# A change to a kernel

A Trainium2 kernel in raw Bass. Each change is traced through the code before it is run; then its result is given, and at the end why.

## The inputs

From the reference program:

~~~python
kernel_name = 'mk_recurrent_d2_jaxref_r8_bc4d9f'
~~~

The reference program's inputs, by name, type and shape:

~~~text
L0_attn_x: float32 [16, 256, 128]
L0_attn_gamma: float32 [128]
L0_attn_w_q: float32 [128, 1024]
L0_attn_w_kv: float32 [128, 2048]
L0_attn_null_kv: float32 [16, 4, 64]
L0_attn_q_scale: float32 [64]
L0_attn_k_scale: float32 [64]
L0_attn_w_out: float32 [1024, 128]
L0_ffn_gate_W: float32 [128, 8]
L0_ffn_gate_b: float32 [8]
L0_ffn_W1: float32 [8, 128, 512]
L0_ffn_b1: float32 [8, 512]
L0_ffn_W2: float32 [8, 512, 128]
L0_ffn_b2: float32 [8, 128]
L1_attn_Wq: float32 [128, 128]
L1_attn_Wk: float32 [128, 128]
L1_attn_Wv: float32 [128, 128]
L1_attn_Wfc: float32 [128, 128]
L1_attn_bfc: float32 [128]
L1_attn_gamma: float32 [128]
L1_attn_beta: float32 [128]
L1_ffn_Wg: float32 [128, 8]
L1_ffn_W1: float32 [8, 128, 512]
L1_ffn_b1: float32 [8, 512]
L1_ffn_W2: float32 [8, 512, 128]
L1_ffn_b2: float32 [8, 128]
~~~

## The kernel

This version passes the check below. Parts that the changes do not touch are left out, as marked.

~~~python
import concourse.bass as bass
from concourse import mybir
from contextlib import ExitStack
F32, I32 = mybir.dt.float32, mybir.dt.int32
ACT, ALU, AX = mybir.ActivationFunctionType, mybir.AluOpType, mybir.AxisListType
NB, N, D = 16, 256, 128
P = 128
T = NB * N
NT = T // P
H, DH = 16, 64
HC = H // 2
NNULL = 2
E, DFF = 8, 512
FC = DFF // P
BLK = 256
# ... lines 16 to 27 left out
ROW = D + 1
# ... lines 29 to 34 left out
NPAIR = H // 2
NU, NQ = 12, 8
# ... lines 37 to 47 left out
def step_uses(b, g, part):
    more = min(2, NB - 1 - b) if isinstance(b, int) else 2
    extra = None
    if isinstance(b, int) and b >= FB + 2:
        extra = {(1, 1): ("xt", "wt"), (3, 1): ("lg", "fold")}.get((g, part))
# ... lines 53 to 60 stand in the diff
for _b in range(NB):
# ... lines 62 to 64 left out
UNITS = [(0, 0), (0, 1), (0, 2), (0, 3), (1, 0), (1, 1), (1, 2), (1, 3), (0, 4), (0, 5), (1, 4), (1, 5)]
def block_kernel(nc, a):
    xe = (nc.dram_tensor("expert_rows0", (NBLK0 * BLK, ROW), F32).ap(), nc.dram_tensor("expert_rows1", (NOROWS + BLK, ROW), F32).ap())
# ... lines 68 to 72 left out
    with ctx:
# ... lines 74 to 77 left out
        bank = [ctx.enter_context(nc.psum_tensor(f"bank{i}", [P, 512], F32)) for i in range(8)]
        RING, SBANK, TBANK, MISC, OB = bank[0:2], bank[2:4], bank[4:6], bank[6], bank[7]
        const = sb("const", [P, C_END])
        ident, tri = const[:, C_ID:C_ID + P], const[:, C_TRI:C_TRI + P]
        nbias = const[:, C_NB:C_NB + 64]
        mask1 = const[:, C_M1:C_M1 + 256]
        ones = sb("ones", [P, P])
        fill = sb("fill", [P, FILL])
        pidx = sb("pidx", [P, 1])
        XN = sb("XN", [P, NT, ROW])
        RA = sb("RA", [P, NT * D])
        RS_ = sb("RS_", [P, NT, D])
        small = sb("small", [P, 640])
        qscale, gamma0, gamma1, beta1 = (small[:, i:i + 1] for i in range(4))
        kscale = small[:, 4:5]
        gateb = small[:, 8:16]
        wn = small[:, 16:48]
        bfc = small[:, 48:176]
        MV = small[:, 176:240].rearrange("p (n s) -> p n s", s=2)
        VE, RSTD, T1, T2 = (small[:, 240 + 32 * i:272 + 32 * i] for i in range(4))
        G1W, G2W = small[:, 368:400], small[:, 400:432]
        ST6 = small[:, 432:624].rearrange("p (n s) -> p n s", s=6)
        gw1, gw0 = small[:, 624:632], small[:, 632:640]
# ... lines 101 to 103 left out
        arena = sb("arena", [P, ARENA])
# ... lines 105 to 112 left out
        qT = take(2 * HC * N).rearrange("p (i c n) -> p i c n", i=2, c=HC)
        kT = take(2 * HC * N).rearrange("p (i c n) -> p i c n", i=2, c=HC)
        alibi = take(H * N).rearrange("p (h n) -> p h n", h=H)
        wqkv = take(3 * H * DH)
        Vt = take(2 * 2 * H * DH).rearrange("p (i t n) -> p i t n", i=2, t=2)
        OT0 = take(NPAIR * N).rearrange("p (c n) -> p c n", c=NPAIR)
        OT1 = take(NPAIR * N).rearrange("p (c n) -> p c n", c=NPAIR)
        OT = (OT0, OT1)
        wo0 = take(HC * D).rearrange("p (c n) -> p c n", c=HC)
        nvT = take(HC * 2 * H).rearrange("p (c n) -> p c n", c=HC)
        nvw = take(D, 2 * H)
        SPb = take(2 * 768).rearrange("p (i n) -> p i n", i=2)
        PTb = take(2 * 768).rearrange("p (i n) -> p i n", i=2)
        rB = take(NPAIR * N).rearrange("p (c n) -> p c n", c=NPAIR)
        xa = take(2 * N).rearrange("p (i n) -> p i n", i=2)
# ... lines 128 to 131 left out
        nkT = take(2 * H)
# ... lines 133 to 140 left out
        comb = take(96).rearrange("p (t n) -> p t n", t=2)
        cT = take(N, 48)
# ... lines 143 to 149 stand in the diff
        at[0] = 0
# ... lines 151 to 188 left out
        FFN0 = ffn_buffers(XNf[:, 0:SIZES[0]], spare[:, 0:SIZES[1]], spare[:, SIZES[1]:SIZES[1] + SIZES[2]],
                           RSf[:, 1536:1536 + SIZES[3]], RSf[:, 1536 + SIZES[3]:1536 + SIZES[3] + SIZES[4]],
                           RA[:, 0:SIZES[5]], RA[:, SIZES[5]:SIZES[5] + SIZES[6]])
        at[0] = FFN1_AT
        FFN1 = ffn_buffers(*[take(n) for n in SIZES])
# ... lines 194 to 202 stand in the diff
            "sn_full", "s_full", "scores_seen", "ttr_done", "sn_step", "exp_done", "nsub_done", "pn_done", "den_step", "pt_full",
# ... lines 204 to 230 left out
        def rsqrt(eng, link, out, x, t1, t2, seed=True, rounds=3):
            if seed:
                link(eng.tensor_scalar(t1.bitcast(I32), x.bitcast(I32), 1, None, ALU.logical_shift_right))
                link(eng.tensor_scalar(out.bitcast(I32), t1.bitcast(I32), -1.0, RSQRT_MAGIC, ALU.mult, ALU.add))
                link(eng.tensor_scalar(t2, x, -0.5, None, ALU.mult))
            for _ in range(rounds):
                link(eng.tensor_tensor(t1, out, t2, ALU.mult))
                link(eng.tensor_tensor(t1, t1, out, ALU.mult))
                link(eng.scalar_tensor_tensor(out=out, in0=t1, scalar=1.5, in1=out, op0=ALU.add, op1=ALU.mult))
# ... lines 240 to 247 left out
        def root_begin(v, link, i0, n):
            s = slice(i0, i0 + n)
            link(v.tensor_scalar(VE[:, s], MV[:, s, 1], EPS, None, ALU.add))
            rsqrt(v, link, RSTD[:, s], VE[:, s], T1[:, s], T2[:, s], rounds=1)
        def root_end(v, link, i0, n):
            s = slice(i0, i0 + n)
# ... lines 254 to 263 stand in the diff
            s = slice(i0, i0 + n)
            v.tensor_scalar(VE2[:, 0, s], MV[:, s, 1], EPS, None, ALU.add)
            link(v.tensor_scalar(VE2[:, 1, s], MV[:, s, 1], 1.0 + EPS, EPS * EPS, ALU.mult, ALU.add))
            rsqrt(v, link, RSTD2[:, :, s], VE2[:, :, s], T3[:, :, s], T4[:, :, s])
            v.scalar_tensor_tensor(out=NMR2[:, :, s], in0=MV[:, s, 0].unsqueeze(1).to_broadcast([P, 2, n]), scalar=-1.0,
                                   in1=RSTD2[:, :, s], op0=ALU.mult, op1=ALU.mult).then_inc(S["stats_ready"], 1)
        def first_norm(act, i0, n, stats):
            act.wait_ge(S["stats_ready"], stats)
            for i in range(i0, i0 + n):
                act.activation(XN[:, i, 0:D], RS_[:, i], ACT.Identity, bias=NMR2[:, 0, i:i + 1], scale=RSTD2[:, 0, i:i + 1])\
                   .then_inc(S["xn_ready"], 1)
        def second_norm(v, i0, n, stats):
            v.wait_ge(S["stats_ready"], stats)
            for i in range(i0, i0 + n):
                v.tensor_scalar(XN2[:, i], RS_[:, i], MV[:, i, 0:1], RSTD2[:, 1, i:i + 1], ALU.subtract, ALU.mult)\
                 .then_inc(S["xn2_ready"], 1)
        def normalise_tiles(act, src, dst, i0, n, stats, done):
            act.wait_ge(S["stats_ready"], stats)
            for i in range(i0, i0 + n):
                act.activation(dst[:, i], src[:, i], ACT.Identity, bias=NMR[:, i:i + 1], scale=RSTD[:, i:i + 1])\
                   .then_inc(done, 1)
        te = lambda x: x.rearrange("p (t e) -> p t e", e=E)
        et = lambda x: x.rearrange("p (e t) -> p e t", e=E)
        cc = lambda lo, n: const[:, lo:lo + n]
        def masks(v, link, mem, M1):
            LG, EQ, TOT, INC, MX, KM, PZ, CNT, CMP = mem
            w8 = cc(C_W8, E).unsqueeze(1).to_broadcast([P, NT, E])
            up = lambda x: x.unsqueeze(2).to_broadcast([P, NT, E])
            link(v.tensor_reduce(MX, te(LG), AX.X, ALU.max))
            link(v.tensor_tensor(te(EQ), te(LG), up(MX), ALU.is_equal))
            link(v.tensor_tensor(te(EQ), te(EQ), w8, ALU.mult))
            link(v.tensor_reduce(KM, te(EQ), AX.X, ALU.max))
            v.tensor_tensor(te(M1), te(EQ), up(KM), ALU.is_equal).then_inc(S["mask_ready"], 1)
        def totals(v, mem, keep, before, total):
            TOT = mem[2]
            v.wait_ge(S["rank_full"], 1)
            v.tensor_copy(keep, before[:, 0:256])
            v.tensor_copy(et(TOT), te(total[:, 0:256]).rearrange("p t e -> p e t")).then_inc(S["rank_evac"], 1)
            v.wait_ge(S["rank_evac"], 1)
# ... lines 303 to 333 left out
            v.tensor_copy(slots[:, 0, :], KM).then_inc(S["slots_ready"], 1)
# ... lines 335 to 362 left out
            v.tensor_copy(RUN, ranked[:, 2 * E * n:2 * E * (n + 1)]).then_inc(S["rank_evac"], 1)
            link(v.tensor_reduce(VAL[:, t0:t0 + n].rearrange("p t k -> p (t k)"), te(EQ2[:, 0:2 * E * n]), AX.X, ALU.add))
            v.tensor_copy(slots[:, 0, t0:t0 + n], VAL[:, t0:t0 + n, 0])
            v.tensor_scalar(slots[:, 1, t0:t0 + n], VAL[:, t0:t0 + n, 1], -1.0, None, ALU.mult).then_inc(S["slots_ready"], 1)
# ... lines 367 to 430 left out
        def ffn_sync(sp, layer, nblk, base, scattered, first_rows=None):
# ... lines 432 to 441 left out
            def step(j, q):
                sp.wait_ge(S["xT_evac"], j + (base + 1))
                load_rows(j + NBUF, q)
                sp.wait_ge(S["ye_evac"], j + (base + 1))
                load_weights(j + NBUF, q)
# ... lines 447 to 482 left out
        def ffn_tensor(pe, layer, nblk, base, counts):
            XT, HB, YB = bank[0:2], bank[2:6], bank[6:8]
# ... lines 485 to 507 left out
            def step(j, q, i, more=2):
                if more >= 2:
                    turn(j + 2, (q + 2) % NBUF, i + (q + 2) // NBUF)
                if more >= 1:
                    up(j + 1, (q + 1) % NBUF, i + (q + 1) // NBUF)
                down(j, q)
# ... lines 514 to 522 left out
        def ffn_scalar(act, layer, nblk, base, counts):
            HB = bank[2:6]
# ... lines 525 to 550 left out
        def ffn_vector(v, layer, nblk, base, counts, flat=NBUF, behind=None):
            XT, YB = bank[0:2], bank[6:8]
# ... lines 553 to 569 left out
            def step(j, q, i, more=True):
                if not layer and not (isinstance(j, int) and j == 0):
                    silu2(j - 1, (q + NBUF - 1) % NBUF)
                if more:
                    evac_x(j + 2, (q + 2) % NBUF, i + (q + 2) // NBUF)
                add_b2(j, q, i)
# ... lines 576 to 583 left out
            for j in range(m, nblk):
                step(j, j % NBUF, j // NBUF, more=j + 2 < nblk)
            if not layer:
                silu2(nblk - 1, (nblk - 1) % NBUF)
# ... lines 588 to 597 stand in the diff
        first_tile = lambda m: 2 * SETS[m][0]
        set_tiles = lambda m: slice(2 * SETS[m][0], 2 * SETS[m][-1] + 2)
# ... lines 600 to 604 left out
        def _(sp):
            def load_x(h):
                s = slice(*XPART[h:h + 2])
                sp.dma_start(RS_[:, s], x_v[:, s]).then_inc(S[f"x_in{h}"], 16)
# ... lines 609 to 616 stand in the diff
                sp.dma_start(kscale[64 * h:64 * h + 64], a["L0_attn_k_scale"].unsqueeze(1)).then_inc(S["scales_in"], 16)
# ... lines 618 to 627 stand in the diff
            sp.dma_start(xe[1][NOROWS:NOROWS + BLK, :].rearrange("(p r) d -> p (r d)", p=P), fill[:, :]).then_inc(S["filled"], 16)
            def fill_part(i):
# ... lines 630 to 632 left out
                sp.dma_start(flat[i * n:i * n + 16 * k].rearrange("(p r) d -> p r d", p=16),
                             fill[0:16, :].unsqueeze(1).to_broadcast([16, k, FILL])).then_inc(S["filled"], 16)
            def load_xa(b, p):
                sp.dma_start(xa[:, p], RA[:, RB(b)]).then_inc(S[f"xa_in{p}"], 16)
            def next_xa(b, p):
                sp.wait_ge(S["sn_full"], b + 2)
                sp.wait_ge(S["ring_full"], ring_use(b, ("unit", NU - 1, 1)) + 1)
                load_xa(b + 3, 1 - p)
            def spread(b):
# ... lines 642 to 644 left out
                sp.dma_start(rdd, cT[2 * H:3 * H, :]).then_inc(S["recip_out"], 16)
# ... lines 646 to 712 left out
        def _(pool):
# ... lines 714 to 720 left out
            def squares(a_, use, slots=range(NQ)):
                for i in slots:
                    t, k = UNITS[i]
                    pool.wait_ge(S["ring_evac"], use(i) + 1)
                    if i >= 2:
                        pool.wait_ge(S["ss_done"], a_ * NQ + (i - 1))
                    r = raw[:, t, 512 * k:512 * k + 512]
                    pool.tensor_tensor(sq[:, i % 2], r, r, ALU.mult).then_inc(S["sq_done"], 1)
            def normalise(a_):
# ... lines 730 to 732 left out
                for _ in range(3):
                    for out, i0, i1, op in ((nw1, y, y, ALU.mult), (nw2, nw1, x, ALU.mult),
                                            (nw1, nw2, c15, ALU.add), (y, y, nw1, ALU.mult)):
                        pool.tensor_tensor(out, i0, i1, op).then_inc(S["newton"], 1)
                        n += 1
                        pool.wait_ge(S["newton"], a_ * 12 + n)
                for t in range(2):
                    for k in range(4):
                        pool.tensor_tensor(raw[:, t, 512 * k:512 * k + 512].rearrange("p (h d) -> p h d", d=DH),
# ... lines 742 to 747 stand in the diff
            def scale_out(b, p):
                last = isinstance(b, int) and b == NB - 1
# ... lines 750 to 757 left out
            def residual0(m, k):
                t = set_tiles(m)
                if k == 0:
                    pool.wait_ge(S[f"x1_in{m % 2}"], (m // 2 + 1) * 32)
                    pool.wait_ge(S["y_evac"], 2 * SETS[m][-1] + 2)
# ... lines 763 to 792 left out
            def step(b, tiles=(), normalised=False, group=None, choice=0):
                p = b % 2
                tiles = list(tiles)
                if b + 1 < NB and not normalised:
                    normalise(b + 1)
                if b + 2 < NB:
                    squares(b + 2, lambda i: ring_use(b, ("unit", i, 2)), range(2))
                if b > FB + 1:
                    norm_root(b - FB - 2)
                if b:
                    scale_out(b - 1, 1 - p)
                for i in range(2, NQ):
                    if b + 2 < NB:
                        squares(b + 2, lambda i: ring_use(b, ("unit", i, 2)), (i,))
                    if group is not None:
                        send_rows(group, choice, *((i - 2, i - 1) if i < 6 else (2 * i - 8, 2 * i - 6)))
                    n = 1 + (i > 5)
                    scatter_rows(pool, 0, 0, tiles[:n], "scattered")
                    tiles = tiles[n:]
                    if b > FB and i >= 6:
                        residual0(b - FB - 1, i - 6)
# ... lines 814 to 819 stand in the diff
            normalise(FB + 2)
# ... lines 821 to 858 left out
            for q in range(8):
# ... lines 860 to 892 stand in the diff
                M = M12[:, t0:t0 + n].rearrange("p t k e -> p (t k e)")
                pe.wait_ge(S["mask_ready"], 2 + g)
                pe.wait_ge(S["rank_evac"], 1 + g)
# ... lines 896 to 900 left out
                mm.then_inc(S["rank_full"], 1)
            def turn1(m, out):
                t0, n = first_tile(m), 2 * len(SETS[m])
                pe.wait_ge(S["xn_ready"], NT + t0 + n)
# ... lines 905 to 907 left out
            def logits1(m, out):
                t0, n = first_tile(m), 2 * len(SETS[m])
                pe.wait_ge(S["gate1_in"], 16)
                for i in range(n):
# ... lines 912 to 921 stand in the diff
                    pe.wait_ge(S["ring_evac"], n - 1)
                if use[0] == "unit":
                    t, k = UNITS[use[1]]
# ... lines 925 to 936 left out
                elif use[0] == "lg":
                    pe.wait_ge(S["ring_evac"], ring_use(b, ("xt", use[1], 0)) + 1)
# ... lines 939 to 954 left out
            def null_scores(p):
                for t in range(2):
                    mm = pe.matmul(MISC[:, 32 * t:32 * t + 32], xa[:, p, t * P:(t + 1) * P], wn, start=True, stop=True)
                mm.then_inc(S["sn_full"], 1)
# ... lines 959 to 999 left out
            def step(b, p, i, more=2, before=True, flushed=False):
# ... lines 1001 to 1006 left out
                for c in range(NPAIR):
# ... lines 1008 to 1010 left out
                    elif more:
                        pe.wait_ge(S["ttr_done"], b * 16 + 16)
# ... lines 1013 to 1018 stand in the diff
                    ring(c, 0)
                    turn_p(b, c)
                    if c == 0 and before and not flushed:
                        turn_comb(b - 1)
                    if c == 3 and more:
                        if before:
# ... lines 1025 to 1074 stand in the diff
            step(1, 1, 0)
            with pe.Fori(0, (FB - 1) // 2) as i:
                step(i * 2 + 2, 0, i + 1)
# ... lines 1078 to 1081 left out
            pe.wait_ge(S["ring_evac"], ring_use(FB, ("unit", NU - 1, 1)) + 1)
# ... lines 1083 to 1085 left out
            for b in range(FB + 1, NB):
                step(b, b % 2, b // 2, more=min(2, NB - 1 - b), flushed=b == FB + 1)
            finish(NB - 1, 1)
# ... lines 1089 to 1095 stand in the diff
                pe.matmul(ZB[:, 0:N], wz, x, start=True, stop=True).then_inc(S["z1_full"], 1)
# ... lines 1097 to 1130 left out
                    weigh1(b - 1)
# ... lines 1132 to 1138 stand in the diff
            pe.wait_ge(S["pt_evac"], 16 * NB)
# ... lines 1140 to 1151 left out
            pe.wait_ge(S["rank_evac"], 5)
# ... lines 1153 to 1169 left out
            pe.wait_ge(S["rank_evac"], 6)
# ... lines 1171 to 1175 left out
            pe.wait_ge(S["rank_evac"], 7)
            pe.wait_ge(S["o1_done"], NB)
            ffn_tensor(pe, 1, NBLK1, NBLK0, loads1)
# ... lines 1179 to 1195 stand in the diff
            def logits1(m, src):
                t0, n = first_tile(m), 2 * len(SETS[m])
                return act.activation(LG[:, E * t0:E * (t0 + n)], src[:, 0:E * n], ACT.Copy)
            def ring_out(use, n_use, bnk, p):
                act.wait_ge(S["ring_full"], n_use + 1)
                src = RING[bnk]
                kind, n = use[0], use[1]
                if kind == "unit":
                    t, k = UNITS[n]
                    dst = raw[:, t, 512 * k:512 * k + 512] if k < 4 else Vt[:, p, t, 512 * (k - 4):512 * (k - 3)]
# ... lines 1206 to 1233 left out
            def out_evac(b, p, i):
                act.wait_ge(S["o_full"], b * 4 + (i + 1))
                act.activation(OT[p][:, 2 * i:2 * i + 2], OB[:, :].rearrange("p (c n) -> p c n", c=2), ACT.Copy)\
# ... lines 1237 to 1243 stand in the diff
                for c in range(NPAIR):
                    if c == 0 and before:
# ... lines 1246 to 1258 left out
                        null_probs(b)
# ... lines 1260 to 1284 stand in the diff
            ffn_scalar(act, 0, NBLK0, 0, loads0)
            for b in range(FB + 1, NB):
# ... lines 1287 to 1296 stand in the diff
                act.wait_ge(S["z1_full"], b + 1)
                if b >= 2:
                    act.wait_ge(S["s1_full"], b - 1)
                act.activation(z1[:, p], bank[0][:, 0:N], ACT.Copy).then_inc(S["z1_evac"], 1)
# ... lines 1301 to 1303 left out
                act.activation(v1[:, b % 4].rearrange("p t n -> p (t n)"), bank[1][:, :], ACT.Copy).then_inc(S["v1_evac"], 1)
            def turned1(b):
# ... lines 1306 to 1308 left out
                act.activation(pt1[:, b % 2], bank[7][:, 0:384], ACT.Copy).then_inc(S["pt1_evac"], 1)
# ... lines 1310 to 1324 left out
            def last_copy():
                t0, n = group_tiles(5)
                for i in range(n):
                    act.activation(XNC[:, i, 0:D], xr[:, t0 + i], ACT.Identity, bias=NMR[:, t0 + i:t0 + i + 1],
                                   scale=RSTD[:, t0 + i:t0 + i + 1]).then_inc(S["copied"], 1)
# ... lines 1330 to 1370 left out
        def _(v):
            link = Chain(v, S["dve_step"])
            def sums(a_, i):
                t, k = UNITS[i]
                v.wait_ge(S["sq_done"], a_ * NQ + (i + 1))
                v.tensor_reduce(ss[:, t, 8 * k:8 * k + 8], sq[:, i % 2].rearrange("p (h d) -> p h d", d=DH),
                                AX.X, ALU.add).then_inc(S["ss_done"], 1)
            def seeds(a_):
                x, y, half = (m[:, :, :].rearrange("p t n -> p (t n)") for m in (ss, rn, xh))
                v.wait_ge(S["ss_done"], (a_ + 1) * NQ)
                v.tensor_scalar(x, x, 1e-24, None, ALU.max).then_inc(S["seed_step"], 1)
                v.wait_ge(S["seed_step"], a_ * 2 + 1)
                v.tensor_scalar(half, x, -0.5, None, ALU.mult)
                v.tensor_scalar(y.bitcast(I32), x.bitcast(I32), 1, None, ALU.logical_shift_right)\
                 .then_inc(S["seed_step"], 1)
# ... lines 1386 to 1429 stand in the diff
                for t in range(2):
                    ins = v.tensor_tensor(snr[:, 32 * t:32 * t + 32].rearrange("p (h n) -> p h n", n=2),
                                          MISC[:, 32 * t:32 * t + 32].rearrange("p (h n) -> p h n", n=2),
                                          rn[:, t, 0:H].unsqueeze(2).to_broadcast([P, H, 2]), ALU.mult)
                ins.then_inc(S["sn_step"], 1)
                v.wait_ge(S["sn_step"], b * 3 + 1)
                v.scalar_tensor_tensor(out=nsn[:, p], in0=snr, scalar=-1.0, in1=nbias, op0=ALU.mult,
                                       op1=ALU.subtract).then_inc(S["sn_step"], 1)
                v.wait_ge(S["sn_step"], b * 3 + 2)
                v.tensor_reduce(nmn[:, p], nsn[:, p].rearrange("p (h n) -> p h n", n=2), AX.X, ALU.min).then_inc(S["sn_step"], 1)
                v.wait_ge(S["sn_step"], b * 3 + 3)
# ... lines 1441 to 1452 left out
            def turned(b, c):
# ... lines 1454 to 1474 left out
            def comb_out(b):
                v.wait_ge(S["comb_full"], b + 1)
                v.tensor_copy(cT, MISC[0:3 * H, 0:N]).then_inc(S["comb_evac"], 1)
            def fold_weights():
# ... lines 1479 to 1482 left out
                v.tensor_scalar(wturn[:, 3], wv1, T2[:, 0:1], None, ALU.subtract).then_inc(S["l1w_ready"], 1)
# ... lines 1484 to 1487 left out
            def norm_rows(m):
                i0, n = first_tile(m), 2 * len(SETS[m])
# ... lines 1490 to 1493 left out
                for i in range(i0, i0 + n):
                    ins = v.bn_aggr(MV[:, i], ST6[:, i])
# ... lines 1496 to 1509 stand in the diff
                    elif more:
                        rows_max(b + 1, 1 - p, 0)
                    if c == 3 and isinstance(b, int) and b in RANK_STEP:
# ... lines 1513 to 1535 left out
                    if c == NPAIR - 1:
                        denominators(b, p)
# ... lines 1538 to 1553 stand in the diff
            comb_out(FB)
# ... lines 1555 to 1672 left out
def constants(np):
# ... lines 1674 to 1689 left out
    alibi = np.zeros((P, H, N), np.float32)
# ... lines 1691 to 1705 left out
    nkp = np.zeros((2 * H, P), np.float32)
    nvT = np.zeros((P, HC, 2 * H), np.float32)
# ... lines 1708 to 1727 left out
~~~

## The check

Each version is built for the chip and then run in the instruction-level simulator with its race detector on. The run must end, and the outputs must be finite and agree with the reference within bounds. A version can fail by a data race, a semaphore race, a deadlock, NaN or inf, wrong values, a read of memory that it has not written, or a refusal by the build. The simulator fills memory that was never written with NaN and refuses most reads of bytes that still belong to an earlier tile.

## Change 1, to the kernel above

~~~diff
--- before.py
+++ after.py
@@ -53,8 +53,8 @@
     return ring_uses(g, part, more) + ([(extra[b == FB + 2], max(b - FB - 3, 0), 0)] if extra else [])
 def step_order(b):
     return [u for g in range(NPAIR) for part in (0, 1) for u in step_uses(b, g, part)]
-RING_FIRST = [("unit", u, 0) for u in range(NU)] + [("qk", s, 0) for s in range(8)] + \
-             [("unit", u, 1) for u in range(8)]
+RING_FIRST = [("unit", u, 0) for u in range(NU)] + [("qk", 0, 0)] + \
+             [use for i in range(1, 8) for use in (("qk", i, 0), ("unit", i - 1, 1))] + [("unit", 7, 1)]
 RING_START = len(RING_FIRST)
 RING_STEP = len(step_order(0))
 RING_AT = {}
@@ -143,7 +143,6 @@
         attn_end = at[0]
         wqT = OT0[:, :, :].rearrange("p c n -> p (c n)")[:, 0:HC * P].rearrange("p (c n) -> p c n", c=HC)
         XN2 = qT[:, :, :, :].rearrange("p i c n -> p (i c n)").rearrange("p (t n) -> p t n", t=NT)
-        XNT = kT[:, :, :, :].rearrange("p i c n -> p (i c n)")
         pre = rB[:, :, :].rearrange("p c n -> p (c n)")[:, 0:10 * NT].rearrange("p (i j n) -> p i j n", i=5, j=2)
         nkp = rB[:, :, :].rearrange("p c n -> p (c n)")[0:2 * H, 512:640]
         VE2, RSTD2, T3, T4, NMR2 = (pre[:, i] for i in range(5))
@@ -194,9 +193,9 @@
         assert at[0] <= FC1
         FFNB = (FFN0, FFN1)
         th = RA[:, SIZES[5] + SIZES[6]:SIZES[5] + SIZES[6] + 4 * D].rearrange("p (i n) -> p i n", i=2)
-        LG0 = RS_[:, :, :].rearrange("p t d -> p (t d)")[:, 1024:]
+        LG0 = OT1[:, :, :].rearrange("p c n -> p (c n)")
         S = {n: sem(n) for n in (
-            "const_in", "x_in0", "x_in1", "x_in2", "gate_in", "gate1_in", "gamma_in", "qkv_in", "scales_in", "w_in", "zero_done", "xe_zero", "ones_ready", "c15_ready", "dve_step",
+            "const_in", "x_in0", "x_in1", "x_in2", "gate_in", "gate1_in", "gamma_in", "wq_in", "wkv_in", "wq_scaled", "wkv_scaled", "nkp_in", "alibi_in", "lg_read", "nv_full", "nv_evac", "scales_in", "w_in", "zero_done", "xe_zero", "ones_ready", "c15_ready", "dve_step",
             "stats_ready", "xn_ready", "xn2_ready", "tok_T", "tok_evac", "tok2_T", "tok2_evac", "logits_full", "lg_evac", "mask_ready",
             "rank_full", "rank_evac", "scale_ready", "nk_ready", "nk_full", "nk_evac", "wqT_full", "wqT_evac", "wn_full", "wn_evac", "owner_ready", "slots_ready", "scattered",
             "xa_in0", "xa_in1", "ring_full", "ring_evac", "sq_done", "ss_done", "seed_done", "newton", "qn_done", "seed_step", "pn_scaled",
@@ -254,10 +253,11 @@
             rsqrt(v, link, RSTD[:, s], VE[:, s], T1[:, s], T2[:, s], seed=False, rounds=2)
             v.scalar_tensor_tensor(out=NMR[:, s], in0=MV[:, s, 0], scalar=-1.0, in1=RSTD[:, s], op0=ALU.mult,
                                    op1=ALU.mult).then_inc(S["stats_ready"], 1)
-        def norm_twice(v, link, src, i0, n):
-            for i in range(i0, i0 + n):
-                ins = v.bn_stats(ST6[:, i], src[:, i])
-            link(ins)
+        def norm_twice(v, link, src, i0, n, stats=True):
+            if stats:
+                for i in range(i0, i0 + n):
+                    ins = v.bn_stats(ST6[:, i], src[:, i])
+                link(ins)
             for i in range(i0, i0 + n):
                 ins = v.bn_aggr(MV[:, i], ST6[:, i])
             link(ins)
@@ -588,10 +588,10 @@
         loads0 = (0,) * NBUF
         loads1 = tuple((NBLK0 + NBUF - 1 - q) // NBUF for q in range(NBUF))
         M1_0 = LG0[:, 256 * 2:256 * 3]
-        mem0 = [LG0[:, 0:256], LG0[:, 256:512], LG0[:, 1280:1536], LG0[:, 1792:2048], LG0[:, 2304:2336], LG0[:, 2336:2368],
-                LG0[:, 2400:2432], LG0[:, 2432:2496], LG0[:, 2496:2816]]
+        mem0 = [LG0[:, 0:256], LG0[:, 256:512], LG0[:, 768:1024], LG0[:, 1024:1280], LG0[:, 1280:1312], LG0[:, 1312:1344],
+                LG0[:, 1344:1376], LG0[:, 1376:1440], LG0[:, 1440:1760]]
         CNT0, CMP0 = mem0[7:9]
-        RANK0 = LG0[:, 2816:3072]
+        RANK0 = LG0[:, 1760:2016]
         xr = RA[:, :].rearrange("p (t d) -> p t d", d=D)
         XPART = (0, 4, 16, NT)
         SETS = [(0, 1), (2, 3), (4, 5), (6, 7)] + [(b,) for b in range(8, NB - 2)] + [(NB - 2, NB - 1)]
@@ -609,8 +609,9 @@
             load_x(0)
             sp.dma_start(gamma0, a["L0_attn_gamma"].unsqueeze(1)).then_inc(S["gamma_in"], 16)
             sp.dma_start(const[:, :], a["const"]).then_inc(S["const_in"], 16)
-            sp.dma_start(wqkv[:, 0:H * DH], a["L0_attn_w_q"]).then_inc(S["qkv_in"], 16)
-            sp.dma_start(wqkv[:, H * DH:3 * H * DH], a["L0_attn_w_kv"]).then_inc(S["qkv_in"], 16)
+            sp.dma_start(wqkv[:, 0:H * DH], a["L0_attn_w_q"]).then_inc(S["wq_in"], 16)
+            sp.dma_start(wqkv[:, H * DH:3 * H * DH], a["L0_attn_w_kv"]).then_inc(S["wkv_in"], 16)
+            sp.dma_start(nkp, a["nkp"]).then_inc(S["nkp_in"], 16)
             load_x(1)
             for h in range(2):
                 sp.dma_start(qscale[64 * h:64 * h + 64], a["L0_attn_q_scale"].unsqueeze(1)).then_inc(S["scales_in"], 16)
@@ -618,10 +619,9 @@
             load_x(2)
             sp.dma_start(gateb, a["L0_ffn_gate_b"].unsqueeze(0).to_broadcast([P, E])).then_inc(S["gate_in"], 16)
             sp.dma_start(gw0, a["L0_ffn_gate_W"]).then_inc(S["gate_in"], 16)
-            sp.dma_start(nkp, a["nkp"]).then_inc(S["w_in"], 16)
             sp.dma_start(nvT, a["nvT"]).then_inc(S["w_in"], 16)
             sp.dma_start(wo0, a["L0_attn_w_out"].rearrange("(c p) n -> p c n", p=P)).then_inc(S["w_in"], 16)
-            sp.dma_start(alibi, a["alibi"]).then_inc(S["w_in"], 16)
+            sp.dma_start(alibi, a["alibi"]).then_inc(S["alibi_in"], 16)
             sp.wait_ge(S["zero_done"], 2)
             sp.dma_start(xe[0].rearrange("r d -> (r d)").rearrange("(p r d) -> p r d", p=64, d=FILL),
                          fill[0:64, :].unsqueeze(1).to_broadcast([64, NBLK0 * BLK // 128, FILL])).then_inc(S["xe_zero"], 16)
@@ -742,6 +742,11 @@
                                            raw[:, t, 512 * k:512 * k + 512].rearrange("p (h d) -> p h d", d=DH),
                                            rn[:, t, 8 * k:8 * k + 8].unsqueeze(2).to_broadcast([P, 8, DH]),
                                            ALU.mult).then_inc(S["qn_done"], 1)
+            pool.wait_ge(S["gamma_in"], 16)
+            pool.wait_ge(S["wkv_in"], 16)
+            for k in range(2, 6):
+                w = wqkv[:, 512 * k:512 * k + 512]
+                pool.tensor_tensor(w, w, gamma0.to_broadcast([P, 512]), ALU.mult).then_inc(S["wkv_scaled"], 1)
             squares(0, lambda i: ring_use(-1, ("unit", i, 0)))
             normalise(0)
             squares(1, lambda i: ring_use(-1, ("unit", i, 1)))
@@ -814,6 +819,7 @@
             step(0)
             pool.wait_ge(S["xe_zero"], 16)
             pool.wait_ge(S["slots_ready"], 1)
+            pool.wait_ge(S["xn_ready"], NT)
             for b in range(1, FB):
                 step(b, range(8 * (b - 1), 8 * b))
             step(FB)
@@ -860,33 +866,24 @@
                 product(q)
         @block.tensor
         def _(pe):
-            def gate_logits(gw, XT, turned, out, groups):
-                def logits(g):
-                    pe.wait_ge(S["tok_evac"], g + 1)
-                    for i in range(4 * g, 4 * g + 4):
-                        mm = pe.matmul(out[:, E * i:E * i + E], XT[:, P * i:P * i + P], gw, start=True, stop=True)
-                    return mm
-                for g in groups:
-                    pe.wait_ge(S["xn_ready"], 4 * g + 4)
-                    if g >= 2:
-                        pe.wait_ge(S["tok_evac"], g - 1)
-                    for i in range(4):
-                        mm = pe.transpose(turned[g % 2][:, P * i:P * i + P], XN[:, 4 * g + i, 0:D], ident)
-                    mm.then_inc(S["tok_T"], 1)
-                    if g:
-                        pe.wait_ge(S["xn2_ready"], 4 * g + 4)
-                        if g >= 2:
-                            pe.wait_ge(S["tok2_evac"], g - 1)
-                        for i in range(4):
-                            mm = pe.transpose(TBANK[g % 2][:, P * i:P * i + P], XN2[:, 4 * g + i, :], ident)
-                        mm.then_inc(S["tok2_T"], 1)
-                    if g > groups[0]:
-                        logits(g - 1)
-                logits(groups[-1]).then_inc(S["logits_full"], 1)
+            def tokens(g):
+                pe.wait_ge(S["xn2_ready"], 4 * g + 4)
+                if g >= 2:
+                    pe.wait_ge(S["tok2_evac"], g - 1)
+                for i in range(4):
+                    mm = pe.transpose(TBANK[g % 2][:, P * i:P * i + P], XN2[:, 4 * g + i, :], ident)
+                mm.then_inc(S["tok2_T"], 1)
+            def logits(g):
+                pe.wait_ge(S["gate_in"], 32)
+                pe.wait_ge(S["tok2_evac"], g + 1)
+                x = RA[:, 512 * g:512 * g + 512] if g else xa[:, :, :].rearrange("p i n -> p (i n)")
+                for i in range(4):
+                    mm = pe.matmul(OB[:, E * (4 * g + i):E * (4 * g + i + 1)], x[:, P * i:P * i + P], gw0, start=True, stop=True)
+                mm.then_inc(S["logits_full"], 1)
             def ranks(M1, before, total):
                 pe.wait_ge(S["mask_ready"], 1)
-                pe.matmul(before[:, 0:256], tri, M1, start=True, stop=True)
-                pe.matmul(total[:, 0:256], ones[:, :], M1, start=True, stop=True).then_inc(S["rank_full"], 1)
+                pe.matmul(before, tri, M1, start=True, stop=True)
+                pe.matmul(total, ones[:, :], M1, start=True, stop=True).then_inc(S["rank_full"], 1)
             def ranks1(g, out):
                 t0, n = group_tiles(g)
                 w = 2 * E * (n + 1)
@@ -912,10 +909,7 @@
                     mm = pe.matmul(out[:, E * i:E * i + E], RSf[:, P * (t0 + i):P * (t0 + i + 1)], gw1, start=True, stop=True)
                 return mm
             pe.wait_ge(S["const_in"], 16)
-            pe.wait_ge(S["xn2_ready"], 4)
-            for i in range(4):
-                mm = pe.transpose(TBANK[0][:, P * i:P * i + P], XN2[:, i, :], ident)
-            mm.then_inc(S["tok2_T"], 1)
+            tokens(0)
             def ring_in(use, bnk, b, p):
                 n = ring_use(b, use)
                 if not isinstance(n, int) or n >= 2:
@@ -1013,6 +1007,8 @@
                         pe.wait_ge(S["ring_evac"], ring_use(b, ("qk", NQ - 1, 1)) + 1)
                         scores(1 - p, 0)
                     if c:
+                        if isinstance(b, int) and b == 0 and c == 1:
+                            pe.wait_ge(S["lg_read"], 1)
                         weigh(b, p, c - 1)
                     elif before and not flushed:
                         weigh(b - 1, 1 - p, NPAIR - 1)
@@ -1025,50 +1021,63 @@
                             pe.wait_ge(S["comb_evac"], b)
                         if g is not None:
                             pe.wait_ge(S["rank_evac"], 2 + g)
+                        if isinstance(b, int) and b == 0:
+                            pe.wait_ge(S["rank_evac"], 1)
                         null_scores(1 - p)
                     if c >= 4 and before:
                         if c == 4 and more:
                             pe.wait_ge(S["sn_step"], b * 3 + 4)
                         project(b - 1, 1 - p, (c - 4) // 2, c % 2)
                     ring(c, 1)
+                    if isinstance(b, int) and b == 0 and c == 1:
+                        ranks(M1_0, MISC[:, 0:256], MISC[:, 256:512])
                     if g is not None and c == 2:
                         pe.wait_ge(S["comb_evac"], b)
                         ranks1(g, MISC)
             def finish(b, p):
                 weigh(b, p, NPAIR - 1)
                 turn_comb(b)
-            pe.wait_ge(S["qkv_in"], 32)
+            def nulls():
+                pe.wait_ge(S["w_in"], 16 * 2)
+                pe.wait_ge(S["ones_ready"], 1)
+                pe.matmul(MISC[:, 2 * P:2 * P + 1], tri, ones[:, 0:1], start=True, stop=True)
+                for c in range(HC):
+                    mm = pe.matmul(MISC[0:2 * H, P:2 * P], nvT[:, c], wo0[:, c], start=(c == 0), stop=(c == HC - 1))
+                mm.then_inc(S["nv_full"], 1)
+                for c in range(HC):
+                    mm = pe.transpose(SBANK[c // 4][:, P * (c % 4):P * (c % 4) + P], wqkv[:, P * c:P * c + P], ident)
+                mm.then_inc(S["wqT_full"], 1)
+            def null_keys():
+                pe.wait_ge(S["nk_ready"], 1)
+                pe.wait_ge(S["nv_evac"], 1)
+                pe.transpose(MISC[:, 0:2 * H], nkp, ident[0:2 * H, 0:2 * H]).then_inc(S["nk_full"], 1)
+            def null_weights():
+                pe.wait_ge(S["nk_evac"], 1)
+                pe.wait_ge(S["wqT_evac"], 1)
+                for c in range(HC):
+                    mm = pe.matmul(MISC[:, 4 * c:4 * c + 4], wqT[:, c], nkT[:, 4 * c:4 * c + 4], start=True, stop=True)
+                mm.then_inc(S["wn_full"], 1)
             pe.wait_ge(S["tok2_evac"], 1)
             for use in RING_FIRST:
+                if use[0] == "unit" and use[2] == 0 and use[1] < 4 or use[1:] in ((8, 0), (9, 0)):
+                    k = UNITS[use[1]][1]
+                    pe.wait_ge(S["wq_scaled" if k < 2 else "wkv_scaled"], k % 2 + 1 if k < 2 else k - 1)
                 if use == ("qk", 0, 0):
-                    pe.wait_ge(S["gate_in"], 32)
-                    gate_logits(gw0, XNT, SBANK, MISC, range(4))
-                if use == ("unit", 0, 1):
-                    gate_logits(gw0, XNT, SBANK, MISC, range(4, NT // 4))
-                    pe.wait_ge(S["w_in"], 16 * 4)
-                    pe.wait_ge(S["nk_ready"], 1)
-                    pe.transpose(OB[:, 0:2 * H], nkp, ident[0:2 * H, 0:2 * H])
-                    pe.wait_ge(S["ones_ready"], 1)
-                    pe.matmul(OB[:, 2 * P:2 * P + 1], tri, ones[:, 0:1], start=True, stop=True)
-                    for c in range(HC):
-                        mm = pe.matmul(OB[0:2 * H, P:2 * P], nvT[:, c], wo0[:, c], start=(c == 0), stop=(c == HC - 1))
-                    mm.then_inc(S["nk_full"], 1)
-                    pe.wait_ge(S["tok2_evac"], NT // 4)
-                    for c in range(HC):
-                        mm = pe.transpose(TBANK[c // 4][:, P * (c % 4):P * (c % 4) + P], wqkv[:, P * c:P * c + P], ident)
-                    mm.then_inc(S["wqT_full"], 1)
-                if use == ("unit", 4, 1):
-                    pe.wait_ge(S["nk_evac"], 1)
-                    pe.wait_ge(S["wqT_evac"], 1)
-                    for c in range(HC):
-                        mm = pe.matmul(OB[:, 4 * c:4 * c + 4], wqT[:, c], nkT[:, 4 * c:4 * c + 4], start=True, stop=True)
-                    mm.then_inc(S["wn_full"], 1)
+                    nulls()
                 ring_in(use, ring_bank(-1, use), -1, use[2])
-            pe.wait_ge(S["ones_ready"], 1)
-            ranks(M1_0, *SBANK)
-            pe.wait_ge(S["wn_evac"], 1)
-            null_scores(0)
-            pe.wait_ge(S["rank_evac"], 1)
+                if use == ("qk", 0, 0):
+                    tokens(1)
+                if use[0] == "unit" and use[2] == 1:
+                    logits(use[1])
+                    if use[1] < 6:
+                        tokens(use[1] + 2)
+                    if use[1] == 4:
+                        null_keys()
+                    if use[1] == 5:
+                        null_weights()
+                    if use[1] == 6:
+                        pe.wait_ge(S["wn_evac"], 1)
+                        null_scores(0)
             pe.wait_ge(S["ring_evac"], ring_use(-1, ("qk", NQ - 1, 0)) + 1)
             scores(0, 0)
             step(0, 0, 0, before=False)
@@ -1089,7 +1098,7 @@
             ZB, VB, OB1, SC, Y2, RT, PT = bank[0], bank[1], bank[2], bank[3], bank[4], bank[5], bank[7]
             def zv1(b):
                 if b >= 12:
-                    pe.wait_ge(S["tok_evac"], NT // 4 + min(b - 12, 2) + 1)
+                    pe.wait_ge(S["tok_evac"], min(b - 12, 2) + 1)
                 x = RSf[:, b * N:(b + 1) * N]
                 if b:
                     pe.wait_ge(S["z1_evac"], b)
@@ -1132,7 +1141,7 @@
             def turn_last(m):
                 turn1(m, RT).then_inc(S["tok_T"], 1)
             def logits_last(m):
-                pe.wait_ge(S["tok_evac"], NT // 4 + m - len(SETS) + 4)
+                pe.wait_ge(S["tok_evac"], m - len(SETS) + 4)
                 logits1(m, RT).then_inc(S["logits_full"], 1)
             pe.wait_ge(S["l1w_in"], 16 * 7)
             pe.wait_ge(S["ring_evac"], RING_ALL)
@@ -1179,17 +1188,15 @@
         @block.scalar
         def _(act):
             act.wait_ge(S["gamma_in"], 16)
-            act.wait_ge(S["tok2_T"], 1)
-            act.activation(xa[:, :, :].rearrange("p i n -> p (i n)"), TBANK[0][:, :], ACT.Copy, scale=gamma0)\
-               .then_inc(S["tok2_evac"], 1)
-            def tokens_out(groups):
-                for g in groups:
-                    act.wait_ge(S["tok_T"], g + 1)
-                    act.activation(XNT[:, 512 * g:512 * g + 512], SBANK[g % 2][:, :], ACT.Copy).then_inc(S["tok_evac"], 1)
-                    if g:
-                        act.wait_ge(S["tok2_T"], g + 1)
-                        act.activation(RA[:, 512 * g:512 * g + 512], TBANK[g % 2][:, :], ACT.Copy, scale=gamma0)\
-                           .then_inc(S["tok2_evac"], 1)
+            act.wait_ge(S["wq_in"], 16)
+            for k in range(2):
+                w = wqkv[:, 512 * k:512 * k + 512]
+                act.activation(w, w, ACT.Copy, scale=gamma0).then_inc(S["wq_scaled"], 1)
+            def tokens_out(g):
+                act.wait_ge(S["tok2_T"], g + 1)
+                dst = RA[:, 512 * g:512 * g + 512] if g else xa[:, :, :].rearrange("p i n -> p (i n)")
+                act.activation(dst, TBANK[g % 2][:, :], ACT.Copy).then_inc(S["tok2_evac"], 1)
+            tokens_out(0)
             def tokens1(m, src):
                 t0, n = first_tile(m), 2 * len(SETS[m])
                 return act.activation(RSf[:, P * t0:P * (t0 + n)], src[:, 0:P * n], ACT.Copy)
@@ -1237,7 +1244,7 @@
                    .then_inc(S["o_evac"], 1)
             def second_layer_norm(m):
                 normalise_tiles(act, xr, XN[:, :, 0:D], first_tile(m), 2 * len(SETS[m]), 4 + m, S["xn_ready"])
-            def step(b, p, more=2, before=True, x1=None):
+            def step(b, p, more=2, before=True, x1=None, first=False):
                 def ring(c, part):
                     for use in step_uses(b, c, part):
                         ring_out(use, ring_use(b, use), ring_bank(b, use), (p + use[2]) % 2)
@@ -1260,25 +1267,27 @@
                     ring(c, 1)
                     if c == 4 and x1:
                         second_layer_norm(x1 - 1)
+                    if first and c < 7:
+                        first_norm(act, 4 + 4 * c, 4, 2)
             for use in RING_FIRST:
                 if use == ("unit", 4, 0):
                     first_norm(act, 0, 4, 1)
                 if use == ("qk", 0, 0):
-                    first_norm(act, 4, 12, 2)
-                    tokens_out(range(4))
-                    act.wait_ge(S["scale_ready"], 1)
-                if use == ("unit", 0, 1):
-                    first_norm(act, 16, NT - 16, 3)
-                    tokens_out(range(4, NT // 4))
                     act.wait_ge(S["wqT_full"], 1)
                     for o in range(2):
-                        ins = act.activation(wqT[:, 4 * o:4 * o + 4], TBANK[o][:, :].rearrange("p (c n) -> p c n", c=4),
+                        ins = act.activation(wqT[:, 4 * o:4 * o + 4], SBANK[o][:, :].rearrange("p (c n) -> p c n", c=4),
                                              ACT.Copy)
                     ins.then_inc(S["wqT_evac"], 1)
+                    act.wait_ge(S["scale_ready"], 1)
                 ring_out(use, ring_use(-1, use), ring_bank(-1, use), use[2])
+                if use == ("qk", 0, 0):
+                    tokens_out(1)
+                if use[0] == "unit" and use[2] == 1 and use[1] < 6:
+                    tokens_out(use[1] + 2)
             for k in range(2):
                 probs(0, 0, 0, k)
-            step(0, 0, before=False)
+            step(0, 0, before=False, first=True)
+            act.wait_ge(S["slots_ready"], 1)
             step(1, 1)
             pairs(act, 2, FB, step)
             out_evac(FB, FB % 2, 3)
@@ -1287,10 +1296,10 @@
                 step(b, b % 2, more=min(2, NB - 1 - b), before=b > FB + 1, x1=b - FB - 1)
             out_evac(NB - 1, 1, 3)
             def turn_last(m):
-                act.wait_ge(S["tok_T"], NT // 4 + m - len(SETS) + 4)
+                act.wait_ge(S["tok_T"], m - len(SETS) + 4)
                 tokens1(m, bank[5]).then_inc(S["tok_evac"], 1)
             def logits_last(m):
-                act.wait_ge(S["logits_full"], 2 + m - len(SETS) + 4)
+                act.wait_ge(S["logits_full"], NT // 4 + m - len(SETS) + 4)
                 logits1(m, bank[5]).then_inc(S["lg_evac"], 1)
             def evac_zv1(b):
                 p = b % 2
@@ -1386,44 +1395,55 @@
                 v.wait_ge(S["seed_step"], a_ * 2 + 2)
                 v.tensor_scalar(y.bitcast(I32), y.bitcast(I32), -1.0, RSQRT_MAGIC,
                                 ALU.mult, ALU.add).then_inc(S["seed_done"], 1)
+            R = 2 * H
             v.wait_ge(S["x_in0"], 16)
             norm_twice(v, link, RS_, 0, 4)
             second_norm(v, 0, 4, 1)
-            v.wait_ge(S["x_in1"], 16)
-            norm_twice(v, link, RS_, 4, 12)
             v.wait_ge(S["scales_in"], 64)
             link(v.tensor_scalar(T1[:, 0:1], qscale, kscale, 8.0, ALU.mult, ALU.mult))
             v.tensor_copy(qscale, T1[:, 0:1]).then_inc(S["scale_ready"], 1)
+            v.wait_ge(S["scale_ready"], 1)
+            v.wait_ge(S["x_in1"], 16)
+            for i in range(4, 16):
+                v.bn_stats(ST6[:, i], RS_[:, i])
             for i in range(NQ):
                 sums(0, i)
+                if i >= 2:
+                    if i == 2:
+                        v.wait_ge(S["x_in2"], 16)
+                    for j in range(3 * i + 10, min(3 * i + 13, NT)):
+                        ins = v.bn_stats(ST6[:, j], RS_[:, j])
             seeds(0)
-            second_norm(v, 4, 12, 2)
-            v.wait_ge(S["x_in2"], 16)
-            norm_twice(v, link, RS_, 16, NT - 16)
-            second_norm(v, 16, NT - 16, 3)
-            v.wait_ge(S["scale_ready"], 1)
-            v.wait_ge(S["w_in"], 16 * 4)
-            v.wait_ge(S["xn_ready"], 4)
-            R = 2 * H
-            nk2 = RS_[0:R, 0, :]
-            link(v.tensor_tensor(nk2, nkp, nkp, ALU.mult))
-            link(v.tensor_reduce(VE[0:R, 0:1], nk2, AX.X, ALU.add))
-            link(v.tensor_scalar(VE[0:R, 0:1], VE[0:R, 0:1], 1e-24, None, ALU.max))
-            rsqrt(v, link, RSTD[0:R, 0:1], VE[0:R, 0:1], T1[0:R, 0:1], T2[0:R, 0:1])
-            v.tensor_scalar(nkp, nkp, RSTD[0:R, 0:1], None, ALU.mult).then_inc(S["nk_ready"], 1)
-            v.wait_ge(S["logits_full"], 2)
-            v.wait_ge(S["gate_in"], 32)
-            link(v.tensor_tensor(mem0[0].rearrange("p (t e) -> p t e", e=E),
-                                 MISC[:, 0:256].rearrange("p (t e) -> p t e", e=E),
-                                 gateb.unsqueeze(1).to_broadcast([P, NT, E]), ALU.add))
-            masks(v, link, mem0, M1_0)
-            v.wait_ge(S["nk_full"], 1)
-            v.tensor_scalar(nkT, OB[:, 0:R], qscale, None, ALU.mult)
-            link(v.tensor_copy(pidx[:, :], OB[:, 2 * P:2 * P + 1]))
+            link(ins)
+            norm_twice(v, link, RS_, 4, NT - 4, False)
+            second_norm(v, 4, 4, 2)
+            v.wait_ge(S["nv_full"], 1)
+            link(v.tensor_copy(pidx[:, :], MISC[:, 2 * P:2 * P + 1]))
             def token_ids():
                 return v.tensor_scalar(XN[:, :, D].bitcast(I32), const[:, C_JJ:C_JJ + NT], float(P), pidx[:, :], ALU.mult, ALU.add)
             token_ids()
-            v.tensor_copy(nvw, OB[0:R, P:2 * P]).then_inc(S["nk_evac"], 1)
+            v.tensor_copy(nvw, MISC[0:R, P:2 * P]).then_inc(S["nv_evac"], 1)
+            second_norm(v, 8, 8, 2)
+            def null_norm():
+                v.wait_ge(S["nkp_in"], 16)
+                nk2 = PTb[0:R, 0, 0:P]
+                link(v.tensor_tensor(nk2, nkp, nkp, ALU.mult))
+                link(v.tensor_reduce(VE[0:R, 0:1], nk2, AX.X, ALU.add))
+                link(v.tensor_scalar(VE[0:R, 0:1], VE[0:R, 0:1], 1e-24, None, ALU.max))
+                rsqrt(v, link, RSTD[0:R, 0:1], VE[0:R, 0:1], T1[0:R, 0:1], T2[0:R, 0:1])
+                v.tensor_scalar(nkp, nkp, RSTD[0:R, 0:1], None, ALU.mult).then_inc(S["nk_ready"], 1)
+            def null_evac():
+                v.wait_ge(S["nk_full"], 1)
+                v.tensor_scalar(nkT, MISC[:, 0:R], qscale, None, ALU.mult).then_inc(S["nk_evac"], 1)
+            def first_logits():
+                v.wait_ge(S["logits_full"], NT // 4)
+                v.wait_ge(S["gate_in"], 32)
+                link(v.tensor_tensor(T2, RSTD2[:, 0], VE2[:, 1], ALU.mult))
+                link(v.tensor_tensor(T2, T2, RSTD2[:, 1], ALU.mult))
+                v.tensor_tensor(te(mem0[0]), te(OB[:, 0:256]), T2.unsqueeze(2).to_broadcast([P, NT, E]), ALU.mult)\
+                 .then_inc(S["lg_read"], 1)
+                v.wait_ge(S["lg_read"], 1)
+                link(v.tensor_tensor(te(mem0[0]), te(mem0[0]), gateb.unsqueeze(1).to_broadcast([P, NT, E]), ALU.add))
             def null_scores(b, p):
                 v.wait_ge(S["sn_full"], b + 1)
                 v.wait_ge(S["newton"], b * 12 + 12)
@@ -1496,14 +1516,17 @@
                 ins.then_inc(S["rows_known"], 1)
             def step(b, p, more=2, routing=False, before=True, flushed=False, x1=None):
                 for c in range(NPAIR):
-                    if routing and c == 1:
+                    if routing and c == 0:
+                        masks(v, link, mem0, M1_0)
+                    if routing and c == 2:
+                        totals(v, mem0, RANK0, MISC[:, 0:256], MISC[:, 256:512])
                         v.wait_ge(S["ones_ready"], 1)
                         counts(v, link, mem0)
-                    if routing and c == 2:
+                    if routing and c == 4:
                         blocks(v, link, CNT0[:, 0:8], CNT0[:, 8:16], CNT0[:, 16:24], CNT0[:, 24:32], CMP0)
-                    if routing and c == 3:
+                    if routing and c == 5:
                         owners(v, link, 0, CNT0[:, 16:24], CMP0, mem0[1][0:1, 0:NJ])
-                    if routing and c == 5:
+                    if routing and c == 6:
                         rows(v, link, mem0, M1_0, RANK0)
                     if c + 1 < NPAIR:
                         rows_max(b, p, c + 1)
@@ -1538,16 +1561,27 @@
                         if before:
                             y_out(b - 1, 1)
             SUMS = {2: (0,), 3: (1,), 4: (2, 3), 5: (4, 5), 6: (6, 7)}
-            for i in range(4):
-                sums(1, i)
+            sums(1, 0)
+            second_norm(v, 16, 4, 2)
+            null_norm()
+            sums(1, 1)
+            second_norm(v, 20, 4, 2)
+            sums(1, 2)
+            second_norm(v, 24, 4, 2)
+            sums(1, 3)
+            second_norm(v, 28, 4, 2)
+            sums(1, 4)
+            null_evac()
+            sums(1, 5)
             v.wait_ge(S["wn_full"], 1)
-            v.tensor_copy(wn, OB[:, 0:R]).then_inc(S["wn_evac"], 1)
-            for i in range(4, NQ):
-                sums(1, i)
-            totals(v, mem0, RANK0, *SBANK)
+            v.tensor_copy(wn, MISC[:, 0:R]).then_inc(S["wn_evac"], 1)
+            sums(1, 6)
             null_scores(0, 0)
+            sums(1, 7)
+            seeds(1)
+            first_logits()
+            v.wait_ge(S["alibi_in"], 16)
             rows_max(0, 0, 0)
-            seeds(1)
             step(0, 0, routing=True, before=False)
             step(1, 1)
             pairs(v, 2, FB, step)
~~~

### Trace

1. The diff, in order.
   - `RING_FIRST`: `("unit", i-1, 1)` now alternates with `("qk", i, 0)`.
   - `XNT` (on `kT`) is removed; `XN2` stays on `qT`.
   - `LG0`, `mem0`, `RANK0` move from `RS_` to `OT1`.
   - `qkv_in` is split; `wq_scaled`, `wkv_scaled`, `nkp_in`, `alibi_in`, `lg_read`, `nv_full`, `nv_evac` are new.
   - `norm_twice` gets `stats`.
   - SP: `nkp` loads early, and `w_in` now counts two loads.
   - Pool: scales `wqkv` slots 2 to 5 by `gamma0`; waits `xn_ready` NT before scattering.
   - PE: `gate_logits` becomes `tokens`/`logits` into `OB`; ranks go to `MISC` in step 0; null work is split up.
   - ACT: scales wq, calls `tokens_out` per group, spreads `first_norm` over step 0.
   - DVE: statistics are interleaved with sums, `second_norm` is in pieces, `first_logits` rescales, routing is shifted.

2. Weight scaling. ACT writes `wqkv` columns 0:1024 after `gamma_in` and `wq_in`. Pool writes 1024:3072 after `wkv_in`. PE waits for k=0: `wq_scaled` 1; k=1: 2; k=2: `wkv_scaled` 1; k=3: 2; units 8 and 9 (k=4, 5): 3 and 4. `nulls` transposes columns 0:1024 after the wait at unit 1. `xa` is now unscaled while the weight rows carry gamma, so the products match. All operands are in SBUF, legal for Pool. Closed.

3. Logit algebra. The old gate input was (x-m)*R0; now it is (x-m)*R1, with R1 = rsqrt(`VE2[:,1]`). `first_logits` forms `RSTD2[:,0]*VE2[:,1]*RSTD2[:,1]` = R0*R1/R1^2 = R0/R1. `rsqrt` does not write its `x`, so `VE2` survives. The bias is added after the `lg_read` wait. Values are right if the `XN2` transposes are right.

4. LG0 space. `OT1` has 8*256 = 2048 columns; `RANK0` ends at 2016, `CMP0` at 1760, and `M1_0` takes 512:768. ACT waits `slots_ready` 1 before step 1, where block 1's output begins to fill `OT1`. The consumer of the owner row is in left-out lines; no finding rests on it.

5. `OB` and `MISC`. Eight `logits` calls write `OB` columns 0:256. Before step 0's first `weigh` PE waits `lg_read`, incremented by the DVE read. `MISC` 256 and 128:256 are read before `nv_evac`, which `null_keys` waits for. `null_weights` waits `nk_evac`. `null_scores(0)` waits `wn_evac`. Ranks at c=1 come after `masks`, and `null_scores` for block 1 waits `rank_evac` 1. These orders hold.

6. Deadlock in the prologue? DVE reaches `nv_full` after `seeds(0)`; PE reaches `nulls` after twelve units, needing ACT only. qk 0 needs Pool's `normalise(0)`, fed by `seeds(0)`, already past. `tokens(4)` sits after unit 2 of block 1 and needs `xn2_ready` 20, which DVE gives after `sums(1,0)`, itself fed by unit 0. `tokens(5)` needs `sums(1,1)`. `null_keys` after unit 4 needs `nk_ready`, given before `sums(1,1)`. No cycle.

7. Does the alternating ring overwrite `raw` too early? `squares` and unit evacuation address slot i as `raw[:, t, 512*k:...]` with (t, k) = `UNITS[i]`, and `normalise` covers slots in the order t, k. Unit 0 of block 1 overwrites slot (0,0) just after qk 1 is issued. That is safe when qk s transposes slot s. The qk branches are left out, but another assignment (one chunk of both t per use) would leave slot (0,0) still needed, making this hunk itself faulty. Slot s is therefore the reading favourable to the change.

8. Where does the qk 0 evacuation land? `qT` is `(i c n)` with i the parity, c=8 chunks, n=256 tokens. Slot (0,0) holds tokens of t=0 and columns 0:512, which is chunks 0 to 3. Transposed, they belong at `qT[:, 0, 0:4, 0:128]`, flat columns 0:128, 256:384, 512:640, 768:896. `XN2` is `qT` flattened with 128 columns per tile, so these are `XN2` tiles 0, 2, 4 and 6. Slot (0,1) lands in chunks 4 to 7: tiles 8, 10, 12, 14.

9. Are tiles 4 and 6 finished with by then? The old code ran `gate_logits(..., range(4))`, the transposes of `XN2` tiles 4 to 15 (tiles 0 to 3 came earlier), before `ring_in` of qk 0, and ACT ran `tokens_out(range(4))` before that evacuation. That freed parity 0 of `qT`. The new PE order is:
   - `ring_in(("qk",0,0))`, which increments `ring_full`;
   - `tokens(1)`, reading `XN2[:, 4..7]`.

   ACT needs only `ring_full` (plus `wqT_full`, `scale_ready` and the like) to write qk 0. Its `tok2_T` 2 wait is inside `tokens_out(1)`, after that write. Nothing printed orders ACT's write of tiles 4 and 6 against PE's read.

10. Does it also meet the DVE writer? `second_norm(v, 8, 8, 2)` writes tiles 8 to 15 after `nv_full`. qk 1's evacuation writes 8, 10, 12, 14 and depends on Pool's `qn_done`, set in motion by the earlier `seeds(0)`. `tokens(2)`, the only PE wait on `xn2_ready` 12, is issued after qk 1 and unit 0. So ACT and DVE write the same bytes unordered, and `tokens(2)` can transpose q data as tokens, or the late norm can destroy q. The engines run independently as the Trainium skill's architecture page states: unsynchronised access to the same memory is a hazard.

11. Could a chunkwise reading of qk rescue it? With qk s filling chunk s, tiles 2s and 2s+1 would be freed in time, but step 7 shows `raw` slot (0,0) overwritten by unit 0 of block 1 while chunks 2 and 3 still need it. Either assignment collides.

12. Remaining places. `first_norm` in step 0 reads `RSTD2`/`NMR2` in `rB`; the first reciprocal refill follows step 1's `turn_comb`, issued after `turn_p` waits on block 1's first `exp_done` counts. `logits(0)` reads `xa` before `null_scores(0)`, ahead of the refill. Tiles 16 to 31 lie in parity 1, written by ACT only in step 0, after `tokens(7)`. The Pool wait on `xn_ready` NT covers the scattered rows.

13. Weighing. Semaphore counts, values and banks trace clean. The overlap of `XN2` with parity 0 of `qT` is unordered on every schedule, and the race detector should meet it before any output is compared. The reservation is that the qk evacuation line is left out. The forecast is a data race in SBUF between ACT's qk 0/qk 1 evacuation and the PE reads and DVE writes of `XN2`.

Verdict before the run: it fails with a data race (chance of passing: 27 in 100).

### Result

The version failed with a data race.

~~~text
RaceCondition: Single-core race (core 0)
WRITE(arena) without proper synchronization with prior op READ(arena) which is PE instruction #38, but this WRITE is only synchronized with PE instructions through #37.
Prior Instruction I-2886 :  PE Matmult wait:S[xn2_ready]>=8 out=[dt.float32@bank5_set:[[512, 128], [1, 128]]] in=[dt.float32@const_set:[[896, 128], [1, 128]], dt.float32@arena_set+7232:[[38840, 128], [1, 128]]] start_tensor_calc=True stop_tensor_calc=True is_transpose=True tile_size=(128, 128) tile_position=(0, 0) 
Current Instruction I-8070 : ACT Activation wait:S[ring_full]>=13 out=[dt.float32@arena_set+6720:[[38840, 128], [256, 4], [1, 128]]] in=[dt.float32@bank0_set:[[512, 128], [1, 512]], 0, dt.float32@small_set:[[640, 128], [1, 1]], 0] func=ActivationFunctionType.Copy  update:S[ring_evac]++1
~~~

## Trying a fix

Steps 8 and 9 found it: I-8070, waiting `ring_full` 13, is qk 0's evacuation at `arena` 6720; I-2886 reads 7232, `XN2` tile 4. Each tile needs its transpose before its overwrite. The freed `kT`, likely first written by qk 2, gives that and keeps the new order.

~~~diff
--- before.py
+++ after.py
@@ -143,5 +143,5 @@
         attn_end = at[0]
         wqT = OT0[:, :, :].rearrange("p c n -> p (c n)")[:, 0:HC * P].rearrange("p (c n) -> p c n", c=HC)
-        XN2 = qT[:, :, :, :].rearrange("p i c n -> p (i c n)").rearrange("p (t n) -> p t n", t=NT)
+        XN2 = kT[:, :, :, :].rearrange("p i c n -> p (i c n)").rearrange("p (t n) -> p t n", t=NT)
         pre = rB[:, :, :].rearrange("p c n -> p (c n)")[:, 0:10 * NT].rearrange("p (i j n) -> p i j n", i=5, j=2)
         nkp = rB[:, :, :].rearrange("p c n -> p (c n)")[0:2 * H, 512:640]
~~~

On `kT`, qk 2 should overwrite tiles 0 to 6 even, after `tokens(1)`, and qk 3 tiles 8 to 14 even, after `tokens(3)`; qk 6 and 7 come later still. Parity 1 waits until step 0. The size is equal and no count changes. The risk is an early use of `kT` in a left-out line, or a second fault that the race hid, so passing is likely. Chance of passing: 87 in 100.

The patched version deadlocked.

~~~text
DeadlockException: Deadlock detected!
simulate(): machine quiescent with 29 timeline(s) still parked — deadlock:
  core 0 I-11664: parked on SemWait { wait: SyncWait { sync_type: semaphore, id: 150, ant_name: Some("sq_done"), wait_mode: sem_ge_imm, wait_value: Some(79), wait_reg: None }, receive_overhead_ns: 7 }
  core 0 I-11666: parked on DeviceAcquire { device: Engine { engine: DVE, component: WAIT_STAGE }, role: OTHER, parts: DeviceParts { mask: 65535, mode: 0 } }
  core 0 I-11668: parked on DeviceAcquire { device: Engine { engine: DVE, component: WAIT_STAGE }, role: OTHER, parts: DeviceParts { mask: 65535, mode: 0 } }
  core 0 I-11670: parked on DeviceAcquire { device: Engine { engine: DVE, component: WAIT_STAGE }, role: OTHER, parts: DeviceParts { mask: 65535, mode: 0 } }
[cut]
~~~

### A second try, on top of the first

The first fault is gone: the race is not reported, and a deadlock that it hid now shows. The printed part, cut after four timelines, has DVE at `sq_done` 79, that is `sums(9, 6)`, fed by Pool in step 7. Originally three `norm_twice` calls raised `stats_ready` to 3, so `second_layer_norm(m)` waits for `4 + m`. The change merges the last two into `norm_twice(v, link, RS_, 4, NT - 4, False)`, leaving 2. With `FB` likely 5, ACT in step 7 waits for 4 at c = 4 while set 0 gives only 3, and evacuates no further unit; the next set likely belongs to step 8. A repair can supply the third count. Lowering `4 + m` would miss left-out waits on the old base, so the prologue's `token_ids()` raises it, after DVE's own wait for 2.

~~~diff
--- before.py
+++ after.py
@@ -1422,5 +1422,5 @@
             def token_ids():
                 return v.tensor_scalar(XN[:, :, D].bitcast(I32), const[:, C_JJ:C_JJ + NT], float(P), pidx[:, :], ALU.mult, ALU.add)
-            token_ids()
+            token_ids().then_inc(S["stats_ready"], 1)
             v.tensor_copy(nvw, MISC[0:R, P:2 * P]).then_inc(S["nv_evac"], 1)
             second_norm(v, 8, 8, 2)
~~~

The prologue ends at `stats_ready` 3 again, so set m brings it to `4 + m` and ACT's wait in step 7 can pass. The waits for 2 are safe: the new increment is ordered after both increments they count, since `second_norm(v, 4, 4, 2)` waits for them first. No data moves. What remains is a left-out waiter on another changed count, or a late race that the deadlock hid. Chance of passing: 85 in 100.

The patched version passed the check.

The run confirms both patches together; the first alone deadlocked, the second was not run alone, and the patched version was not run on a chip. They cure both faults: `XN2` leaves `qT`, and `stats_ready` regains its third count. No printed overlap of work is given up. "Lowering `4 + m` would miss left-out waits" was a guess, as was `FB` likely 5; no printed wait rules out `3 + m` in `second_layer_norm`, the other place to mend.

## Why change 1 failed

When two engines access the same `arena` bytes and at least one of them writes, semaphores must order the two accesses. In the passing kernel, `gate_logits(..., range(4))` preceded qk 0 on PE and `tokens_out(range(4))` preceded its evacuation on ACT, so parity 0 of `qT` was already read. The change issues `tokens(1)` after qk 0 on PE, and nothing orders ACT's write of tiles 4 and 6 after their transposes. On a chip the overlap could do harm: the engines run in parallel and synchronise only through semaphores (the Trainium skill's architecture page).

The second rule: a wait for a running count holds only while the increments before it number what its base assumes.

The trace in hindsight. The forecast was right. Steps 8 and 9 decided it, with the tiles and the engines the message names.

False: step 6, "needing ACT only". The units also need Pool, which increments `wkv_scaled`. The deadlock that the second run showed came later, in the blocks' steps.

False: step 13, "Semaphore counts, values and banks trace clean". The first layer's `stats_ready` ended one short of the base of `4 + m`. The second run hung, and the patched version, which adds that count, passed.

Step 7 guessed the slot form of the left-out qk branch; the printed pattern confirms it. Step 11 is therefore moot. Step 10's DVE overlap was not reported by any run; the patched version lacks it on `qT` because `XN2` has moved to `kT`.

To carry over. When a change interleaves phases that share a buffer through a second view, compute the tiles each evacuation overwrites and check that semaphores place it after their last read and last write. When it merges calls that increment a semaphore, recount every later wait on it.
